# A change to a kernel

A Trainium2 kernel in raw Bass. Each change is traced through the code before it is run; then its result is given, and at the end why.

## The inputs

From the reference program:

~~~python
kernel_name = 'mk_gnn_preln_d2_gnn_r32_e559c8'
~~~

The reference program's inputs, by name, type and shape:

~~~text
x: float32 [512, 1024]
src: int32 [8192]
dst: int32 [8192]
edge_weight: float32 [8192]
L0_gnn_W_hh: float32 [2048, 1024]
L0_gnn_b_hh: float32 [1024]
L0_gnn_W_oo: float32 [2048, 1024]
L0_gnn_b_oo: float32 [1024]
L0_gnn_W_ho: float32 [2048, 1024]
L0_gnn_b_ho: float32 [1024]
L0_gnn_W_a: float32 [1024, 1]
L0_gnn_b_a: float32 [1]
L0_gnn_W_hn: float32 [2048, 1024]
L0_gnn_b_hn: float32 [1024]
L0_gnn_W_on: float32 [2048, 1024]
L0_gnn_b_on: float32 [1024]
L1_gnn_W: float32 [1024, 1024]
L1_gnn_b: float32 [1024]
~~~

## The kernel

This version passes the check below. Parts that the changes do not touch are left out, as marked.

~~~python
from contextlib import ExitStack
import concourse.bass as bass
from concourse import mybir
from concourse.alu_op_type import AluOpType as ALU
ACT = mybir.ActivationFunctionType
AX = mybir.AxisListType
F32, F32R, BF16, F16 = mybir.dt.float32, mybir.dt.float32r, mybir.dt.bfloat16, mybir.dt.float16
F8, U8, I32 = mybir.dt.float8e4, mybir.dt.uint8, mybir.dt.int32
P = 128
EPS = 1e-5
TINY = 1e-30
BIG = float(2 ** 20)
MARK = 64.0
# ... lines 14 to 19 stand in the diff
    runs.append((T - first, TILE_OO, first - TILE_OO))
    runs.append((T - TILE_OO, TILE_HH, TILE_OO - TILE_HH))
    runs.append((T - TILE_HH, 0, TILE_HH))
    return runs
class Step:
    def __init__(self, eng, sem):
        self.eng, self.sem, self.n = eng, sem, 0
    def __call__(self, ins):
        self.n += 1
        ins.then_inc(self.sem, 1)
        self.eng.wait_ge(self.sem, self.n)
def build(nc, x, src, dst, edge_w, W_hh, b_hh, W_oo, b_oo, W_ho, b_ho, W_a, b_a, W_hn, b_hn, W_on, b_on,
          W_1, b_1, out):
    N, D = x.shape
    E = src.shape[0]
    B, K, T = N // P, D // P, E // P
    H = D // 2
    CT = 8
    NC = T // CT
    CE = CT * P
    RUNS = tile_order(T)
    TE = T - TILE_HH
    kind_of = lambda i: 0 if i < T - TILE_OO else 1
    kinds = [(W_ho, b_ho), (W_oo, b_oo)]
    UNITS = 2 * len(kinds)
    C_TOP = K * UNITS
    C_HH = C_TOP + 2 * K
    C_BOT = C_HH + 2 * K
# ... lines 48 to 53 stand in the diff
        elif C_HH <= c < C_BOT:
            w, row = W_hh, (c - C_HH) * P
        elif c < C_L1:
            bottom = c >= C_BOT
            q, k = (c - (C_BOT if bottom else C_TOP)) // K, c % K
            w, row = (W_hn if bool(q) != bottom else W_on), bottom * D + k * P
        else:
            w, row = W_1, (c - C_L1) * P
        return w[row:row + P, :]
    with ExitStack() as ctx:
        place = [(nc.sbuf_base + 31) // 32 * 32]
        size = {F32: 4, F32R: 4, I32: 4, BF16: 2, F16: 2, U8: 1}
        def sb(name, shape, dt, over=None):
            n = size[dt]
            for d in shape[1:]:
                n *= d
            at = place[0] if over is None else over
            t = nc.alloc_sbuf_tensor_at(name, shape, dt, offset=at)
            if over is None:
                place[0] += (n + 31) // 32 * 32
                assert place[0] <= nc.sbuf_usable_end, (name, place[0])
            return t, at
        def sem(name):
            return ctx.enter_context(nc.semaphore(name))
        banks = ctx.enter_context(nc.psum_tensor("banks", [P, 8 * H], F32))
        bank = [banks[:, i * H:(i + 1) * H] for i in range(8)]
        xf, at = sb("xf", [P, B, D], F32)
        STAGE = 8
        stage, _ = sb("stage", [P, STAGE, H], F32, over=at)
        fT_hi, _ = sb("fT_hi", [P, K, N], F32R)
        fT_lo, _ = sb("fT_lo", [P, K, N], F32R)
        SLOTS = 4
        w_raw, at = sb("w_raw", [P, SLOTS, D], F32)
        out_stage, _ = sb("out_stage", [P, 8, H], F32, over=at)
        w_hi, at = sb("w_hi", [P, 4, D], F32R)
        w_lo, _ = sb("w_lo", [P, 4, D], F32R)
        RING = 4
        pair_size = 2 * (3 + 1) * N * 2
        pick_dst = [sb(f"pick_dst{r}", [P, 2, 3, N], BF16, over=at + r * pair_size)[0] for r in range(RING)]
        pick_src = [sb(f"pick_src{r}", [P, 2, N], BF16, over=at + r * pair_size + 2 * 3 * N * 2)[0]
                    for r in range(RING)]
        member, at = sb("member", [P, B, E], U8)
        hn_hi, _ = sb("hn_hi", [P, B, D], F32R, over=at)
# ... lines 97 to 108 stand in the diff
        masked, _ = sb("masked", [P, CE], U8)
        lift, at = sb("lift", [P, CE], F32)
        tally, _ = sb("tally", [P, E // 2], U8, over=at)
        ids_row, _ = sb("ids_row", [T, 2, P], I32, over=at)
        ids_rowf, _ = sb("ids_rowf", [T, 3, P], F32, over=at + 2 * P * 4)
        e_part, at_e = sb("e_part", [P, 3, T], F32)
        pair_row, _ = sb("pair_row", [1, 3, T // 2], F32, over=at_e)
        nibble, _ = sb("nibble", [1, T // 8, 4], F32, over=at_e + 3 * T // 2 * 4)
        ident, _ = sb("ident", [P, P], F32)
        node_no, _ = sb("node_no", [P, N], F16)
# ... lines 119 to 124 stand in the diff
        tile_lo, _ = sb("tile_lo", [T, 2], F32)
        pair_word, _ = sb("pair_word", [1, T // 8], I32)
        w_col, at = sb("w_col", [P, T, 4], BF16)
        part16, _ = sb("part16", [P, T], BF16)
        rest, _ = sb("rest", [P, T], F32, over=at)
        at_w = at
# ... lines 131 to 136 stand in the diff
        ba_rep, _ = sb("ba_rep", [P, 1], F32)
        ones_f, _ = sb("ones_f", [P, 1], F32)
        nhalf, _ = sb("nhalf", [P, B], F32)
        stats, _ = sb("stats", [P, B, 2, 6], F32)
        mv, _ = sb("mv", [P, B, 2], F32)
        veps, _ = sb("veps", [P, B], F32)
        rstd, _ = sb("rstd", [P, B], F32)
        count, _ = sb("count", [P, B, 2], F32)
        cmax, _ = sb("cmax", [P, B, NC], F32)
        deg_in, _ = sb("deg_in", [P, B], F32)
        deg_out, _ = sb("deg_out", [P, B], F32)
        wsum, _ = sb("wsum", [P, B], F32)
        w_out, _ = sb("w_out", [P, B], F32)
        f_dst, _ = sb("f_dst", [P, B], F32)
        f_src, _ = sb("f_src", [P, B], F32)
        rden, _ = sb("rden", [P, B], F32)
        mx, _ = sb("mx", [P, B], F32)
        mrest, _ = sb("mrest", [P, B], F32)
# ... lines 155 to 160 stand in the diff
        words_ready = sem("words_ready"); x_in = [sem(f"x_in{b}") for b in range(B)]
        ids_in = sem("ids_in"); wa_in = sem("wa_in")
        dst_in = [sem(f"dst_in{s}") for s in range(REPS)]
        bias_in = [sem(f"bias_in{s}") for s in range(2)]
        w_in = [sem(f"w_in{s}") for s in range(SLOTS)]
        stored = [sem(f"stored{s}") for s in range(STAGE)]
        row_in = [sem(f"row_in{s}") for s in range(ROWS)]
        hi_done = sem("hi_done"); lo_done = sem("lo_done"); chunk_used = sem("chunk_used")
        bank_done = sem("bank_done"); evac = sem("evac")
# ... lines 170 to 173 left out
        fT_hi_done = sem("fT_hi_done"); fT_lo_done = sem("fT_lo_done")
        member_done = sem("member_done"); count_done = sem("count_done"); edge_done = sem("edge_done")
# ... lines 176 to 181 left out
        hn_hi_done = sem("hn_hi_done"); hn_lo_done = sem("hn_lo_done")
        z_done = sem("z_done"); x_again = sem("x_again")
        x2_step = sem("x2_step"); t_ready = sem("t_ready"); out_ready = sem("out_ready")
# ... lines 185 to 193 stand in the diff
                else:
                    eng.wait_ge(bank_done, before + max(j, 1))
            elif unit == TOP:
                if j in (1, 7):
                    eng.wait_ge(chunk_used, first + (2 * K if j == 1 else K))
                else:
                    eng.wait_ge(bank_done, before + (j - 1 if j > 1 else 6))
            elif j == (3 if unit == HH else 7):
# ... lines 202 to 223 stand in the diff
        def send_lift(eng, c):
            eng.wait_ge(lift_ready, c + 1)
            for a in range(0, P, 32):
                eng.dma_start(lift_row[c, :, a:a + 32], liftT[a:a + CT, c % 2, :]).then_inc(lift_out, 16)
        def fetch_lift(eng, c):
            eng.wait_ge(lift_out, 16 * 4 * (c + 1))
            eng.wait_ge(count_done, 2 * B)
            if c >= 1:
                eng.wait_ge(max_done, B * c)
            eng.dma_start(lift[:, :], lift_row[c].rearrange("t p -> (t p)").partition_broadcast(P)).then_inc(lift_in, 16)
        block = ctx.enter_context(nc.Block())
        AB = ((0, 0), (0, 1), (1, 0))
        fT, wS, hn, adjT = (fT_hi, fT_lo), (w_hi, w_lo), (hn_hi, hn_lo), (adjT_hi, adjT_lo)
        @block.sync
        def _(sp):
            for b in range(B):
                sp.dma_start(xf[:, b, :], x[b * P:(b + 1) * P, :]).then_inc(x_in[b], 16)
            for a, arr in enumerate((src, dst, edge_w)):
                tgt = ids_row[:, a, :] if a < 2 else ids_rowf[:, a, :]
                for i0, t0, n in RUNS:
                    sp.dma_start(tgt[i0:i0 + n], arr[t0 * P:(t0 + n) * P].rearrange("(t p) -> t p", p=P)).then_inc(ids_in, 16)
# ... lines 245 to 251 stand in the diff
            for c in range(SLOTS):
                load(c)
            sp.dma_start(wa_rep[:, :], W_a.rearrange("d o -> (d o)").partition_broadcast(P)).then_inc(wa_in, 16)
            sp.dma_start(ba_rep[:, :], b_a.partition_broadcast(P)).then_inc(wa_in, 16)
            load_bias(0, b_ho)
# ... lines 257 to 273 stand in the diff
                load(c)
            sp.wait_ge(evac, 8 * UNITS + 8)
            load_bias(4, b_hh)
            for c in range(C_HH + LEAD, C_BOT + SLOTS):
                load(c)
            for c in range(SP_LIFT, NC):
                send_lift(sp, c)
                fetch_lift(sp, c)
            sp.wait_ge(me_done, 1)
            load_bias(5, b_1)
            sp.dma_start(hf[:, :, :], h_row.rearrange("(b p) d -> p b d", p=P)).then_inc(h_back, 16)
            sp.wait_ge(hn_lo_done, B)
            for c in range(C_BOT + SLOTS, C_BOT + K):
                load(c)
            for b in range(B):
                sp.dma_start(hf[:, b, :], x[b * P:(b + 1) * P, :]).then_inc(x_again, 16)
            for c in range(C_BOT + K, C_END):
                load(c)
            for j in range(8):
                m, n = j // 2, j % 2
                sp.wait_ge(out_ready, j + 1)
                sp.dma_start(out[m * P:(m + 1) * P, n * H:(n + 1) * H], out_stage[:, j, :]).then_inc(out_stored, 16)
            sp.wait_ge(out_stored, 16 * 8)
        @block.gpsimd
        def _(pool):
# ... lines 299 to 301 left out
            pool.iota(node_id[:, :], [[P, B]], base=0, channel_multiplier=1,
# ... lines 303 to 307 left out
            pool.affine_select(out=ident[:, :], in_=ident[:, :], compare_op=ALU.not_equal, fill=1.0, base=0,
                               pattern=[[-1, P]], channel_multiplier=1).then_inc(consts, 1)
            pool.wait_ge(consts, 6)
            def power(n, dst_t, src_t, ready, done):
                pool.wait_ge(ready, n)
# ... lines 313 to 341 stand in the diff
                pool.wait_ge(adj_done, T // 2 + pair - (RING - 1))
                t = 2 * pair
                pool.tensor_scalar(pick_src[pair % RING][:, 0, :], node_no[:, :], ids_f[:, 0, t:t + 1], None,
# ... lines 345 to 348 left out
        def _(act):
            def dst_rep_load(c):
                i0 = c * CT
                for p0, t0, n in RUNS:
                    a, z = max(i0, p0), min(i0 + CT, p0 + n)
                    if a < z:
                        t = t0 + a - p0
                        act.dma_start(dst_rep[:, c % REPS, (a - i0) * P:(z - i0) * P],
                                      dst[t * P:(t + z - a) * P].partition_broadcast(P)).then_inc(dst_in[c % REPS], 16)
            def hi(c):
                act.wait_ge(w_in[c % SLOTS], 16 * (c // SLOTS + 1))
                if c >= 4:
                    act.wait_ge(chunk_used, c - 3)
                act.activation(w_hi[:, c % 4, :], w_raw[:, c % SLOTS, :], ACT.Copy).then_inc(hi_done, 1)
# ... lines 363 to 367 left out
            for f in range(K):
                act.wait_ge(hT_ready, f + 1)
                act.activation(fT_hi[:, f, :], bank[f][:, :], ACT.Copy).then_inc(fT_hi_done, 1)
            hi(2)
# ... lines 372 to 385 stand in the diff
                if half or b:
                    act.wait_ge(count_done, half * B + b)
                act.activation(tally[:, :], member[:, b, half * (E // 2):(half + 1) * (E // 2)], ACT.Copy,
                               accum_out=count[:, b, half:half + 1]).then_inc(count_done, 1)
            def high_of_edges(side):
                for g in range(K // 2):
                    act.wait_ge(hhT_ready, side * (K // 2) + g + 1)
                    act.activation(fT_hi[:, 2 * g:2 * g + 2, side * 2 * P:(side + 1) * 2 * P],
                                   bank[4 + g].rearrange("p (f e) -> p f e", f=2), ACT.Copy).then_inc(hh_hi_done, 1)
            sends = {after: c for c, after in enumerate(SEND_AFTER)}
            fetches = {after: c for c, after in enumerate(FETCH_AFTER)}
            for c in range(4, C_BOT):
                if c == C_HH + 4:
                    act.wait_ge(chunk_used, C_HH)
                    high_of_edges(0)
# ... lines 401 to 412 stand in the diff
                    count_nodes(1, c - 20)
                if c in sends:
                    send_lift(act, sends[c])
# ... lines 416 to 418 left out
            def pick(pair, tiles, first_pair):
                slot = pair % RING
# ... lines 421 to 428 left out
                part = pick_src[slot][:, tiles[0]:2, :]
                act.activation(part, part.bitcast(F16), ACT.Relu, bias=ones_f[:, 0:1], scale=-1.0).then_inc(odd_ready, 1)
            for pair in range(T // 2):
                if pair == 0:
                    act.wait_ge(hh_logits, TILE_HH)
# ... lines 434 to 439 left out
            for s in range(B):
                act.wait_ge(adjT_done, s + 1)
                act.activation(adjwT[:, s, :], bank[4 + s][:, :], ACT.Copy).then_inc(adjwT_ready, 1)
            for pair in range(EARLY, T // 2):
                pick(pair, (1,), T // 2)
                if pair % CT == CT - 1:
                    act.wait_ge(h_back, 16)
                    b = pair // CT
                    act.activation(hn_hi[:, b, :], hf[:, b, :], ACT.Copy).then_inc(hn_hi_done, 1)
            for s in range(B):
                act.wait_ge(adjT_done, B + s + 1)
                act.activation(adjT_hi[:, s, :], bank[4 + s][:, :], ACT.Copy).then_inc(adjT_hi_done, 1)
            for c in range(C_BOT, C_BOT + 4):
                hi(c)
            for f in range(K):
                act.wait_ge(z_done, f + 1)
                act.activation(fT_hi[:, f, :], bank[f][:, :], ACT.Copy).then_inc(fT_hi_done, 1)
            act.wait_ge(adjwT_ready, B)
            for s in range(B):
                act.activation(adjT_hi[:, s, :], adjwT[:, s, :], ACT.Copy).then_inc(adjT_hi_done, 1)
# ... lines 460 to 466 left out
            for f in range(K):
                act.wait_ge(z_done, K + f + 1)
                act.activation(fT_hi[:, f, :], bank[f][:, :], ACT.Copy).then_inc(fT_hi_done, 1)
# ... lines 470 to 472 left out
        def _(dve):
            step = Step(dve, own)
            def build_member(c, b):
                if b == 0:
                    dve.wait_ge(dst_in[c % REPS], 16 * dst_loads(c))
                ins = dve.tensor_scalar(member[:, b, c * CE:(c + 1) * CE], dst_rep[:, c % REPS, :],
                                        node_id[:, b:b + 1], MARK, ALU.is_equal, ALU.mult)
                if b == B - 1:
                    ins.then_inc(member_done, 1)
# ... lines 482 to 496 left out
            def lo(c):
                dve.wait_ge(hi_done, c + 1)
                if c >= 4:
                    dve.wait_ge(chunk_used, c - 3)
                dve.tensor_tensor(w_lo[:, c % 4, :], w_raw[:, c % SLOTS, :], w_hi[:, c % 4, :].bitcast(F32), ALU.subtract
                                  ).then_inc(lo_done, 1)
            norm_stats(range(B), x_in)
            dve.tensor_scalar(veps[:, :], mv[:, :, 1], EPS, None, ALU.add).then_inc(var_ready, 1)
            lo(0)
            dve.wait_ge(rstd_ready, 1)
            for b in range(B):
                dve.tensor_scalar(xf[:, b, :], xf[:, b, :], mv[:, b, 0:1], rstd[:, b:b + 1], ALU.subtract,
                                  ALU.mult).then_inc(h_pre, 1)
            dve.wait_ge(ids_in, 16 * 3 * len(RUNS))
            step(dve.tensor_copy(ids_rowf[:, 0:2, :], ids_row[:, 0:2, :]))
            dve.wait_ge(consts, 6)
            block_no = ids_row[:, 0, :].bitcast(F32)
            step(dve.tensor_scalar(block_no, ids_rowf[:, 1, :], float(P), None, ALU.is_ge))
            for b in range(2, B):
                step(dve.scalar_tensor_tensor(block_no, ids_rowf[:, 1, :], float(b * P), block_no, ALU.is_ge, ALU.add))
            dve.tensor_reduce(tile_lo[:, 0:1], block_no, AX.X, ALU.min)
# ... lines 518 to 523 stand in the diff
                    "o (p r) -> o p r", r=2), AX.X, op))
            for k in range(4):
                ins = dve.memset(nibble[:, :, k:k + 1], float(16 ** k))
            step(ins)
            step(dve.scalar_tensor_tensor(pair_row[:, 2, :], pair_row[:, 1, :], 4.0, pair_row[:, 0, :], ALU.mult, ALU.add))
            step(dve.tensor_tensor(nibble[:, :, :], nibble[:, :, :], pair_row[:, 2, :].rearrange("o (w k) -> o w k", k=4),
                                   ALU.mult))
            step(dve.tensor_reduce(pair_row[:, 0, 0:T // 8], nibble[:, :, :], AX.X, ALU.add))
            dve.tensor_copy(pair_word[:, :], pair_row[:, 0, 0:T // 8]).then_inc(words_ready, 1)
            def split3(parts, whole, n):
                src_ap = whole
                for k in range(3):
                    step(dve.tensor_copy(part16[:, :], src_ap))
                    step(dve.tensor_copy(parts[:, k, :], part16[:, :]))
                    if k < 2:
                        step(dve.tensor_tensor(rest[:, :], src_ap, parts[:, k, :], ALU.subtract))
                        src_ap = rest[:, :]
            for f in range(K):
# ... lines 542 to 559 stand in the diff
                dve.transpose(liftT[:, c % 2, :], lifted[:, c % 2, :]).then_inc(lift_ready, 1)
            def chunk_max(c):
                dve.wait_ge(lift_in, 16 * (c + 1))
                for b in range(B):
                    if c or b:
# ... lines 565 to 577 stand in the diff
            for c in range(1, 4):
                lo(c)
            split3(w_part, ids_f[:, 2, :], T)
            dve.memset(w_col[:, :, 0:1], 1.0)
            step(dve.tensor_copy(w_col[:, :, 1:4], w_part.rearrange("p k t -> p t k")))
            step(dve.memset(lifted[:, :, :], 0.0))
            dve.wait_ge(words_ready, 1)
            dve.wait_ge(wa_in, 32)
            def keep_top(banks):
                for j in banks:
                    m, n = j // 2, j % 2
                    bank_ready(dve, TOP, j)
                    dve.tensor_tensor(xf[:, m, n * H:(n + 1) * H], bank[j][:, :],
                                      bias[:, 0 if m < BLOCK_H else 1, n * H:(n + 1) * H], ALU.add).then_inc(evac, 1)
            def low_of_edges(side):
                for g in range(K // 2):
                    dve.wait_ge(hh_hi_done, side * (K // 2) + g + 1)
                    part = (slice(None), slice(2 * g, 2 * g + 2), slice(side * 2 * P, (side + 1) * 2 * P))
                    dve.tensor_tensor(fT_lo[part], bank[4 + g].rearrange("p (f e) -> p f e", f=2),
                                      fT_hi[part].bitcast(F32), ALU.subtract).then_inc(hh_lo_done, 1)
            lifts = {after: c for c, after in enumerate(LIFT_AFTER)}
            maxes = {after: c for c, after in enumerate(MAX_AFTER)}
# ... lines 600 to 613 stand in the diff
                    step(dve.tensor_reduce(deg_in[:, :], count[:, :, :], AX.X, ALU.add))
                if c == C_TOP + 11:
# ... lines 616 to 622 stand in the diff
                    low_of_edges(0)
                if c == C_HH + 7:
                    low_of_edges(1)
                if c in lifts:
# ... lines 627 to 629 left out
            dve.wait_ge(bias_in[0], 48)
            for r in range(TILE_HH):
# ... lines 632 to 636 left out
                dve.scalar_tensor_tensor(h_edge[:, 0, r, :], h_edge[:, 0, r, :], 0.0, wa_rep[:, :], ALU.max, ALU.mult,
                                         accum_out=logit[:, TE + r:TE + r + 1]).then_inc(hh_logits, 1)
            def spread(word, pair, parts, first_pair):
                k, slot = pair % 4, pair % RING
# ... lines 641 to 643 left out
                with dve.Fori(lo_b, hi_b + 1) as b:
                    for r in range(2):
                        t = pair * 2 + r
                        dve.scalar_tensor_tensor(pick_dst[slot][:, r, :, bass.ds(b * P, P)],
                                                 node_no[:, None, bass.ds(b * P, P)].broadcast_to([P, 3, P]),
                                                 ids_f[:, 1, t:t + 1], parts[:, :, t:t + 1].broadcast_to([P, 3, P]),
                                                 ALU.is_equal, ALU.mult)
                dve.memset(pair_end[:, first_pair + pair:first_pair + pair + 1], 0.0).then_inc(pair_ready, 1)
# ... lines 652 to 658 stand in the diff
                    spread(words[pair // 4], pair, w_part, 0)
                if t == TE - 2:
                    chunk_max(6)
            chunk_max(7)
            dve.wait_ge(max_done, B * NC)
            step(dve.tensor_reduce(mx[:, :], cmax[:, :, :], AX.X, ALU.max))
# ... lines 665 to 685 left out
            dve.tensor_tensor(w_out[:, :], mrest[:, :], deg_out[:, :], ALU.mult).then_inc(wdeg_ready, 1)
            dve.wait_ge(fac_ready, 1)
            for b in range(B):
                dve.tensor_scalar(adj[:, b, :], bank[b][:, :], f_dst[:, b:b + 1], None, ALU.mult).then_inc(adj_ready, 1)
# ... lines 690 to 692 left out
            dve.tensor_tensor(me[:, :], rest[:, :], lb[:, :], ALU.subtract).then_inc(arg_ready, 1)
# ... lines 694 to 708 left out
            for b in range(B):
                dve.tensor_scalar(adj[:, b, :], bank[b][:, :], rden[:, b:b + 1], None, ALU.mult).then_inc(adj_ready, 1)
            def low_of(dst_t, s, psum, hi_t, hi_sem, hi_n, done):
                dve.wait_ge(hi_sem, hi_n)
                dve.tensor_tensor(dst_t[:, s, :], psum, hi_t[:, s, :].bitcast(F32), ALU.subtract).then_inc(done, 1)
# ... lines 714 to 725 left out
            def second_x(m):
                for n in range(2):
# ... lines 728 to 730 left out
                    dve.scalar_tensor_tensor(xf[:, m, a:z], xf[:, m, a:z], 0.0, hf[:, m, a:z], ALU.max,
                                             ALU.add).then_inc(x2_step, 1)
                dve.wait_ge(x2_step, 2 * m + 2)
                norm_stats((m,))
            def root(m):
                dve.tensor_scalar(veps[:, :], mv[:, :, 1], EPS, None, ALU.add).then_inc(var_ready, 1)
            def second_h(m):
                dve.wait_ge(rstd_ready, 2 + m)
                step(dve.tensor_tensor(rstd[:, m:m + 1], rstd[:, m:m + 1], f_src[:, m:m + 1], ALU.mult))
                dve.tensor_scalar(hf[:, m, :], xf[:, m, :], mv[:, m, 0:1], rstd[:, m:m + 1], ALU.subtract,
                                  ALU.mult).then_inc(h_pre, 1)
# ... lines 742 to 762 left out
            dve.wait_ge(bias_in[1], 48)
            for j in range(8):
# ... lines 765 to 768 left out
                dve.scalar_tensor_tensor(out_stage[:, j, :], out_stage[:, j, :], 0.0, xf[:, m, a:z], ALU.max,
                                         ALU.add).then_inc(out_ready, 1)
        @block.tensor
        def _(pe):
# ... lines 773 to 784 left out
                        ins.then_inc(hT_ready, 1)
            pe.wait_ge(words_ready, 1)
            pe.wait_ge(ids_ready, 1)
# ... lines 788 to 798 stand in the diff
                    for p, (a, b) in enumerate(AB):
                        ins = pe.matmul(bank[j][:, :], fT[a][:, k, m * P:(m + 1) * P],
                                        wS[b][:, slot, n * H:(n + 1) * H],
                                        start=(k == 0 and p == 0), stop=(k == K - 1 and p == 2))
                    if k == K - 1 and j != banks[-1]:
# ... lines 804 to 812 stand in the diff
                chunk(C_TOP + k, k, k % 4, range(2, 8), 8 * UNITS - 8)
            for k in range(K):
                chunk(C_TOP + K + k, k, k % 4, range(2), 8 * UNITS - 8)
            def transpose_edges(side):
                for r in range(TILE_HH):
                    pe.wait_ge(hh_in[side][r], 16)
                for g in range(K // 2):
                    if side == 0:
                        pe.wait_ge(evac, 8 * UNITS + g + 3)
# ... lines 822 to 830 left out
            pe.wait_ge(evac, 8 * UNITS + 8)
            for k in range(2 * K):
                if k == K - 2:
                    transpose_edges(1)
                side = k // K
                pe.wait_ge(hh_lo_done, side * (K // 2) + (k % K) // 2 + 1)
                pe.wait_ge(lo_done, C_HH + k + 1)
                for j in range(2 * TILE_HH):
# ... lines 839 to 843 left out
                    if k == 2 * K - 1 and j < 2 * TILE_HH - 1:
                        ins.then_inc(bank_done, 1)
                ins.then_inc(chunk_used, 1)
# ... lines 847 to 858 left out
            def adj_sum(first_pair, deg):
                for pair in range(T // 2):
                    k, slot = pair % 4, pair % RING
# ... lines 862 to 887 left out
            pe.wait_ge(hh_logits, TILE_HH)
# ... lines 889 to 920 left out
            def products(c0, blocks):
                banks = range(2 * blocks[0], 2 * blocks[-1] + 2)
                for k in range(K // 2):
                    chunk(c0 + k, k, k % 4, banks, None)
                for m in blocks:
                    for k in range(K // 2, K):
                        if m == blocks[0]:
                            pe.wait_ge(lo_done, c0 + k + 1)
                        for n in range(2):
# ... lines 930 to 933 left out
                            if k == K - 1 and 2 * m + n != banks[-1]:
                                ins.then_inc(bank_done, 1)
                        if m == blocks[-1]:
                            ins.then_inc(chunk_used, 1)
            features(range(B), 0, 0, True)
            pe.wait_ge(fT_lo_done, 2 * K)
# ... lines 940 to 944 left out
            pe.wait_ge(fT_lo_done, 3 * K)
# ... lines 946 to 964 left out
~~~

## The check

Each version is built for the chip and then run in the instruction-level simulator with its race detector on. The run must end, and the outputs must be finite and agree with the reference within bounds. A version can fail by a data race, a semaphore race, a deadlock, NaN or inf, wrong values, a read of memory that it has not written, or a refusal by the build. The simulator fills memory that was never written with NaN and refuses most reads of bytes that still belong to an earlier tile.

## Change 1, to the kernel above

~~~diff
--- before.py
+++ after.py
@@ -14,6 +14,7 @@
 MARK_F8 = 2.0
 TILE_HH, TILE_OO = 2, 12
 BLOCK_H = 1
+EARLY_TILES = 16
 def tile_order(T):
     first = 16
     runs = [(0, first, T - first)]
@@ -48,6 +49,10 @@
     C_L1 = C_BOT + 2 * K
     C_END = C_L1 + K
     def chunk_rows(c):
+        if c < 2 * K:
+            q, half, side = c % 4, c // K, (c // 4) % 2
+            row = side * D + 2 * q * P
+            return W_ho[row:row + 2 * P, half * H:(half + 1) * H].rearrange("(k p) d -> p k d", k=2)
         if c < C_TOP:
             u, k = c // K, c % K
             w, row = kinds[u // 2][0], (u % 2) * D + k * P
@@ -97,12 +102,12 @@
         hn_lo, _ = sb("hn_lo", [P, B, D], F32R, over=at + B * D * 4)
         hf, _ = sb("hf", [P, B, D], F32, over=at + 2 * B * D * 4)
         adjwT, _ = sb("adjwT", [P, B, N], F32, over=at + 3 * B * D * 4)
-        ROWS, REPS = 5, 6
+        ROWS, REPS = 5, 4
         rows, at = sb("rows", [P, ROWS, 2, D], F32)
-        dst_rep, _ = sb("dst_rep", [P, REPS, CE], I32, over=at)
         adjT_hi, _ = sb("adjT_hi", [P, B, N], F32R, over=at + ROWS * 2 * D * 4 - 2 * B * N * 4)
         adjT_lo, _ = sb("adjT_lo", [P, B, N], F32R, over=at + ROWS * 2 * D * 4 - B * N * 4)
         h_edge, at = sb("h_edge", [P, 2, TILE_HH, D], F32)
+        dst_rep, _ = sb("dst_rep", [P, REPS, CE], I32, over=at)
         adj, _ = sb("adj", [P, B, N], F32, over=at)
         wa_rep, _ = sb("wa_rep", [P, D], F32)
         bias, at = sb("bias", [P, 2, D], F32)
@@ -119,6 +124,7 @@
         zeros, _ = sb("zeros", [P, P], BF16)
         ids_f, _ = sb("ids_f", [P, 3, T], F32)
         ids_i, _ = sb("ids_i", [P, 2, T], I32)
+        ids_right, _ = sb("ids_right", [P, 2, EARLY_TILES], I32)
         node_id, _ = sb("node_id", [P, B], F32)
         w_part, _ = sb("w_part", [P, 3, T], F32, over=at_e)
         pair_end, _ = sb("pair_end", [P, T], BF16)
@@ -131,6 +137,7 @@
         logit, at = sb("logit", [P, T], F32)
         ex, _ = sb("ex", [P, T], F32, over=at)
         lb, _ = sb("lb", [P, T], F32)
+        logit2, _ = sb("logit2", [P, EARLY_TILES], F32)
         lifted, _ = sb("lifted", [P, 2, 32], F32)
         liftT, _ = sb("liftT", [P, 2, 32], F32)
         me, _ = sb("me", [P, T], F32, over=at_w + T * 4)
@@ -155,6 +162,7 @@
         mpart, _ = sb("mpart", [P, B, 3], BF16)
         table = [[nc.dram_tensor(f"table{k}{s}", [N, D], F32, kind="Internal").ap() for s in range(2)]
                  for k in range(3)]
+        table_left = [nc.dram_tensor(f"table_left{s}", [N, H], F32, kind="Internal").ap() for s in range(2)]
         h_row = nc.dram_tensor("h_row", [N, D], F32, kind="Internal").ap()
         lift_row = nc.dram_tensor("lift_row", [NC, CT, P], F32, kind="Internal").ap()
         h_out = sem("h_out"); hh_in = [[sem(f"hh_in{side}{r}") for r in range(TILE_HH)] for side in range(2)]; hhT_ready = sem("hhT_ready"); hh_hi_done = sem("hh_hi_done"); hh_lo_done = sem("hh_lo_done"); hh_logits = sem("hh_logits"); h_back = sem("h_back")
@@ -185,9 +193,16 @@
         out_stored = sem("out_stored")
         TOP, HH, BOT, L1 = UNITS, UNITS + 1, UNITS + 2, UNITS + 3
         first_chunk = {TOP: C_TOP, HH: C_HH, BOT: C_BOT, L1: C_L1}
-        done_before = {TOP: 7 * UNITS, HH: 7 * UNITS + 6, BOT: 7 * UNITS + 9, L1: 7 * UNITS + 15}
+        in_halves = 4 * 3
+        in_units = in_halves + 7 * (UNITS - 2)
+        done_before = {TOP: in_units, HH: in_units + 6, BOT: in_units + 9, L1: in_units + 15}
+        def half_ready(eng, part, m):
+            if m == B - 1:
+                eng.wait_ge(chunk_used, 4 * (part + 1))
+            else:
+                eng.wait_ge(bank_done, 3 * part + m + 1)
         def bank_ready(eng, unit, j):
-            first, before = first_chunk.get(unit, K * unit), done_before.get(unit, 7 * unit)
+            first, before = first_chunk.get(unit, K * unit), done_before.get(unit, in_halves + 7 * (unit - 2))
             if unit == BOT:
                 if j in (1, 7):
                     eng.wait_ge(chunk_used, first + (K if j == 1 else 2 * K))
@@ -202,22 +217,28 @@
                 eng.wait_ge(chunk_used, first + (2 * K if unit == HH else K))
             else:
                 eng.wait_ge(bank_done, before + j + 1)
-        MIX = 48
-        EDGES_BY = [0] * C_BOT
-        for c in range(20, C_BOT):
-            if c < 28:
-                n = 2 * (c - 19)
-            elif c < 36:
-                n = 16 + min(2 * (c - 27), 13 + (c - 34))
+        MIX, WHOLE = 48, 2
+        JOBS = [(i, 0) for i in range(EARLY_TILES)]
+        for i in range(EARLY_TILES):
+            JOBS += [(i, 1), (EARLY_TILES + i, WHOLE)]
+        JOBS += [(i, WHOLE) for i in range(2 * EARLY_TILES, TE)]
+        JOBS_MIX = MIX + EARLY_TILES
+        last_job = {i: n for n, (i, part) in enumerate(JOBS)}
+        JOBS_BY = [0] * C_BOT
+        for c in range(13, C_BOT):
+            if c < 22:
+                n = min(2 * (c - 12), EARLY_TILES)
+            elif c < 38:
+                n = EARLY_TILES + 2 * (c - 21)
             elif c < C_HH:
-                n = 30 + min(c - 35, 10)
+                n = 48 + (c - 37)
             else:
-                n = min(40 + (c - C_HH + 1) // 2, MIX)
-            EDGES_BY[c] = n
-        LIFT_AFTER = (24, 28, 33, 38, 46, C_HH + 15)
-        SEND_AFTER = (26, 30, 34, 40, 47, C_HH + 15)
-        FETCH_AFTER = (27, 31, 36, 42, C_HH, C_HH + 15)
-        MAX_AFTER = (29, 34, 38, 45, C_HH + 8)
+                n = min(58 + (c - C_HH + 1) // 2, JOBS_MIX)
+            JOBS_BY[c] = n
+        LIFT_AFTER = (30, 38, 40, 42, 50, C_HH + 15)
+        SEND_AFTER = (32, 40, 42, 45, 51, C_HH + 15)
+        FETCH_AFTER = (33, 41, 44, 47, C_HH + 5, C_HH + 15)
+        MAX_AFTER = (35, 43, 46, C_HH + 1, C_HH + 10)
         def pairs_after(i):
             return range(2 * i, 2 * i + 2) if i < TE - MIX - 1 else range(2 * i, T // 2)
         SP_LIFT = 6
@@ -245,7 +266,10 @@
             def load(c):
                 if c >= SLOTS:
                     sp.wait_ge(lo_done, c - SLOTS + 1)
-                sp.dma_start(w_raw[:, c % SLOTS, :], chunk_rows(c)).then_inc(w_in[c % SLOTS], 16)
+                to = w_raw[:, c % SLOTS, :]
+                if c < 2 * K:
+                    to = to.rearrange("p (k d) -> p k d", k=2)
+                sp.dma_start(to, chunk_rows(c)).then_inc(w_in[c % SLOTS], 16)
             def load_bias(n, vec):
                 sp.dma_start(bias[:, n % 2, :], vec.partition_broadcast(P)).then_inc(bias_in[n % 2], 16)
             LEAD = 7
@@ -257,17 +281,30 @@
             load_bias(1, b_oo)
             sp.wait_ge(h_ready, B)
             sp.dma_start(h_row.rearrange("(b p) d -> p b d", p=P), xf[:, :, :]).then_inc(h_out, 16)
-            for c in range(SLOTS, K + LEAD):
+            for c in range(SLOTS, 4 + LEAD):
                 load(c)
-            for u in range(UNITS):
+            for part in range(4):
+                for m in range(B):
+                    e = B * part + m
+                    sp.wait_ge(evac, e + 1)
+                    half = part // 2
+                    sp.dma_start(table[0][part % 2][m * P:(m + 1) * P, half * H:(half + 1) * H],
+                                 stage[:, e % STAGE, :]).then_inc(stored[e % STAGE], 16)
+                    if half == 0:
+                        sp.dma_start(table_left[part][m * P:(m + 1) * P, :],
+                                     stage[:, e % STAGE, :]).then_inc(stored[e % STAGE], 16)
+                for c in range(4 * (part + 1) + LEAD, 4 * (part + 2) + LEAD if part < 3 else 3 * K + LEAD):
+                    load(c)
+            load_bias(2, b_hn)
+            for u in range(2, UNITS):
                 for j in range(8):
                     e = 8 * u + j
                     sp.wait_ge(evac, e + 1)
                     m, n = j // 2, j % 2
                     sp.dma_start(table[u // 2][u % 2][m * P:(m + 1) * P, n * H:(n + 1) * H],
                                  stage[:, e % STAGE, :]).then_inc(stored[e % STAGE], 16)
-                if u % 2 == 1:
-                    load_bias(2 + u // 2, (b_hn, b_on)[u // 2])
+                if u == UNITS - 1:
+                    load_bias(3, b_on)
                 for c in range(K * (u + 1) + LEAD, K * (u + 2) + LEAD):
                     load(c)
             for c in range(C_TOP + LEAD + K, C_HH + LEAD):
@@ -313,29 +350,41 @@
                 pool.tensor_tensor(dst_t[:, :], src_t[:, :], nhalf[:, :], ALU.pow).then_inc(done, 1)
             power(1, rstd, veps, var_ready, rstd_ready)
             pool.wait_ge(ids_ready, 1)
-            def fetch(i):
-                kind, slot = kind_of(i), i % ROWS
-                if i >= ROWS:
-                    pool.wait_ge(edge_done, i - ROWS + 1)
+            def fetch(n):
+                i, part = JOBS[n]
+                kind, slot = kind_of(i), n % ROWS
+                cols = slice(0, D) if part == WHOLE else slice(part * H, (part + 1) * H)
+                if n >= ROWS:
+                    pool.wait_ge(edge_done, n - ROWS + 1)
                 for side in range(2):
-                    pool.indirect_dma_start(out=rows[:, slot, side, :], out_offset=None, in_=table[kind][side],
-                                            in_offset=bass.IndirectOffsetOnAxis(ap=ids_i[:, side, i:i + 1], axis=0)
+                    rows_of, ids = table[kind][side], ids_i[:, side, i:i + 1]
+                    if part == 0:
+                        rows_of = table_left[side]
+                    elif part == 1:
+                        rows_of, ids = rows_of.rearrange("n (h d) -> (n h) d", h=2), ids_right[:, side, i:i + 1]
+                    pool.indirect_dma_start(out=rows[:, slot, side, cols], out_offset=None, in_=rows_of,
+                                            in_offset=bass.IndirectOffsetOnAxis(ap=ids, axis=0)
                                             ).then_inc(row_in[slot], 16)
-            def tables_stored(kind):
+            def tables_stored(times):
                 for s in range(STAGE):
-                    pool.wait_ge(stored[s], 16 * 2 * (kind + 1))
-            pool.wait_ge(h_out, 16)
-            for side in range(2):
-                for r in range(TILE_HH):
-                    i = TE + r
-                    pool.indirect_dma_start(out=h_edge[:, side, r, :], out_offset=None, in_=h_row,
-                                            in_offset=bass.IndirectOffsetOnAxis(ap=ids_i[:, side, i:i + 1], axis=0)
-                                            ).then_inc(hh_in[side][r], 16)
-            tables_stored(0)
-            for i in range(TE):
-                if i and kind_of(i) != kind_of(i - 1):
-                    tables_stored(kind_of(i))
-                fetch(i)
+                    pool.wait_ge(stored[s], 16 * (times + 1))
+            def fetch_h_edges():
+                pool.wait_ge(h_out, 16)
+                pool.wait_ge(member_done, NC)
+                for side in range(2):
+                    for r in range(TILE_HH):
+                        i = TE + r
+                        pool.indirect_dma_start(out=h_edge[:, side, r, :], out_offset=None, in_=h_row,
+                                                in_offset=bass.IndirectOffsetOnAxis(ap=ids_i[:, side, i:i + 1], axis=0)
+                                                ).then_inc(hh_in[side][r], 16)
+            for n, (i, part) in enumerate(JOBS):
+                times = 2 * (kind_of(i) + 1) if part else 1
+                if n == 0 or times != stored_times:
+                    tables_stored(times)
+                    stored_times = times
+                if n == 3 * EARLY_TILES:
+                    fetch_h_edges()
+                fetch(n)
             power(1, f_dst, wsum, wsum_ready, fac_ready)
             power(1, f_src, w_out, wdeg_ready, fac_ready)
             for pair in range(T // 2):
@@ -372,14 +421,22 @@
             for c in range(REPS):
                 dst_rep_load(c)
             hi(3)
+            def evacuate_half(part):
+                if part == 0:
+                    act.wait_ge(h_out, 16)
+                else:
+                    act.wait_ge(evac, B * part)
+                for m in range(B):
+                    e = B * part + m
+                    half_ready(act, part, m)
+                    if e >= STAGE:
+                        act.wait_ge(stored[e % STAGE], 16 * (e // STAGE + 1))
+                    act.activation(stage[:, e % STAGE, :], bank[m][:, :], ACT.Copy).then_inc(evac, 1)
             def evacuate(u):
-                if u == 0:
-                    act.wait_ge(h_out, 16)
                 for j in range(8):
                     e = 8 * u + j
                     bank_ready(act, u, j)
-                    if e >= STAGE:
-                        act.wait_ge(stored[e % STAGE], 16 * (e // STAGE))
+                    act.wait_ge(stored[e % STAGE], 16 * (e // STAGE + 1))
                     act.activation(stage[:, e % STAGE, :], bank[j][:, :], ACT.Copy).then_inc(evac, 1)
             def count_nodes(half, b):
                 act.wait_ge(member_done, (half + 1) * NC // 2)
@@ -401,12 +458,13 @@
                 if c == C_HH + 8:
                     high_of_edges(1)
                 hi(c)
-                if c == 11:
-                    for r in range(REPS, NC):
-                        act.wait_ge(member_done, r - REPS + 1)
-                        dst_rep_load(r)
-                if c in (11, 27):
-                    evacuate((c - 11) // K)
+                if 5 <= c < 5 + NC - REPS:
+                    act.wait_ge(member_done, c - 4)
+                    dst_rep_load(c - 1)
+                if c in (7, 15):
+                    evacuate_half(c // 4 - 1)
+                if c == 27:
+                    evacuate(2)
                 if c in (15, 16, 17, 18):
                     count_nodes(0, c - 15)
                 if c in (20, 21, 22, 23):
@@ -518,6 +576,7 @@
             dve.tensor_reduce(tile_lo[:, 1:2], block_no, AX.X, ALU.max).then_inc(idsf_ready, 1)
             dve.wait_ge(idsT_ready, 1)
             step(dve.tensor_copy(ids_f[:, :, :], bank[K - 1][:, 0:3 * T].rearrange("p (a t) -> p a t", a=3)))
+            dve.tensor_scalar(ids_right[:, :, :], ids_f[:, 0:2, 0:EARLY_TILES], 2.0, 1.0, ALU.mult, ALU.add)
             dve.tensor_copy(ids_i[:, :, :], ids_f[:, 0:2, :]).then_inc(ids_ready, 1)
             for k, op in enumerate((ALU.min, ALU.max)):
                 step(dve.tensor_reduce(pair_row[:, k, :], bank[K - 1][0:1, (3 + k) * T:(4 + k) * T].rearrange(
@@ -542,18 +601,24 @@
                 dve.wait_ge(fT_hi_done, f + 1)
                 dve.tensor_tensor(fT_lo[:, f, :], bank[f][:, :], fT_hi[:, f, :].bitcast(F32), ALU.subtract
                                   ).then_inc(fT_lo_done, 1)
-            def edge(i):
-                r = i % ROWS
-                dve.wait_ge(row_in[r], (i // ROWS + 1) * 32)
-                step(dve.tensor_tensor(rows[:, r, 0, :], rows[:, r, 0, :], rows[:, r, 1, :], ALU.add))
-                dve.scalar_tensor_tensor(rows[:, r, 0, :], rows[:, r, 0, :], 0.0, wa_rep[:, :], ALU.max, ALU.mult,
-                                         accum_out=logit[:, i:i + 1]).then_inc(edge_done, 1)
+            def edge(n):
+                i, part = JOBS[n]
+                r = n % ROWS
+                cols = slice(0, D) if part == WHOLE else slice(part * H, (part + 1) * H)
+                to = logit2[:, i:i + 1] if part == 1 else logit[:, i:i + 1]
+                dve.wait_ge(row_in[r], (n // ROWS + 1) * 32)
+                step(dve.tensor_tensor(rows[:, r, 0, cols], rows[:, r, 0, cols], rows[:, r, 1, cols], ALU.add))
+                dve.scalar_tensor_tensor(rows[:, r, 0, cols], rows[:, r, 0, cols], 0.0, wa_rep[:, cols], ALU.max, ALU.mult,
+                                         accum_out=to).then_inc(edge_done, 1)
             def lift_chunk(c):
                 a, z = c * CT, (c + 1) * CT
-                dve.wait_ge(edge_done, min(z, TE))
+                dve.wait_ge(edge_done, max(last_job[i] for i in range(a, min(z, TE))) + 1)
                 if c == NC - 1:
                     dve.wait_ge(hh_logits, TILE_HH)
-                step(dve.tensor_scalar(lb[:, a:z], logit[:, a:z], ba_rep[:, 0:1], None, ALU.add))
+                if a < EARLY_TILES:
+                    step(dve.scalar_tensor_tensor(lb[:, a:z], logit[:, a:z], ba_rep[:, 0:1], logit2[:, a:z], ALU.add, ALU.add))
+                else:
+                    step(dve.tensor_scalar(lb[:, a:z], logit[:, a:z], ba_rep[:, 0:1], None, ALU.add))
                 step(dve.tensor_scalar(lifted[:, c % 2, 0:CT], lb[:, a:z], BIG, None, ALU.add))
                 if c >= 2:
                     dve.wait_ge(lift_out, 16 * 4 * (c - 1))
@@ -565,13 +630,25 @@
                         dve.wait_ge(max_done, B * c + b)
                     dve.tensor_tensor_reduce(masked[:, :], lift[:, :], member[:, b, c * CE:(c + 1) * CE], 1.0 / MARK, 0.0,
                                              ALU.mult, ALU.max, cmax[:, b, c:c + 1]).then_inc(max_done, 1)
+            def evacuate_half(part):
+                dve.wait_ge(bias_in[0], 16)
+                dve.wait_ge(h_out, 16)
+                dve.wait_ge(evac, B * part)
+                n = part // 2
+                for m in range(B):
+                    e = B * part + m
+                    half_ready(dve, part, m)
+                    if e >= STAGE:
+                        dve.wait_ge(stored[e % STAGE], 16 * (e // STAGE + 1))
+                    dve.tensor_tensor(stage[:, e % STAGE, :], bank[B + m][:, :], bias[:, 0, n * H:(n + 1) * H],
+                                      ALU.add).then_inc(evac, 1)
             def evacuate(u):
                 kind = u // 2
                 dve.wait_ge(bias_in[kind % 2], 16 * (kind // 2 + 1))
                 for j in range(8):
                     e = 8 * u + j
                     bank_ready(dve, u, j)
-                    dve.wait_ge(stored[e % STAGE], 16 * (e // STAGE))
+                    dve.wait_ge(stored[e % STAGE], 16 * (e // STAGE + 1))
                     n = j % 2
                     dve.tensor_tensor(stage[:, e % STAGE, :], bank[j][:, :], bias[:, kind % 2, n * H:(n + 1) * H],
                                       ALU.add).then_inc(evac, 1)
@@ -600,14 +677,14 @@
             done = 0
             for c in range(4, C_BOT):
                 lo(c)
-                if c < 20:
-                    for part in (2 * (c - 4), 2 * (c - 4) + 1):
-                        build_member(part // B, part % B)
-                for i in range(done, EDGES_BY[c]):
-                    edge(i)
-                done = max(done, EDGES_BY[c])
-                if c == 19:
-                    evacuate(1)
+                if c < 4 + NC:
+                    for b in range(B):
+                        build_member(c - 4, b)
+                if c in (11, 19):
+                    evacuate_half(c // 4 - 1)
+                for n in range(done, JOBS_BY[c]):
+                    edge(n)
+                done = max(done, JOBS_BY[c])
                 if c == 35:
                     evacuate(3)
                     dve.wait_ge(count_done, 2 * B)
@@ -616,7 +693,7 @@
                     dve.wait_ge(bias_in[1], 32)
                     dve.wait_ge(bias_in[0], 32)
                     for s in range(STAGE):
-                        dve.wait_ge(stored[s], 16 * UNITS)
+                        dve.wait_ge(stored[s], 16 * (UNITS + 1))
                     keep_top(range(2, 8))
                 if c == C_HH + 3:
                     keep_top(range(2))
@@ -652,7 +729,7 @@
             words = [dve.value_load(pair_word[0:1, q:q + 1], min_val=0, max_val=16 ** 4 - 1) for q in range(T // 8)]
             chunk_max(5)
             for t in range(MIX, TE):
-                edge(t)
+                edge(EARLY_TILES + t)
                 if t % CT == CT - 1 or t == TE - 1:
                     lift_chunk(t // CT)
                 for pair in pairs_after(t - MIX):
@@ -788,11 +865,9 @@
             for b in range(B):
                 ins = pe.transpose(bank[K - 1][:, b * P:(b + 1) * P], xf[:, b, (K - 1) * P:K * P], ident[:, :])
             ins.then_inc(hT_ready, 1)
-            def chunk(c, k, slot, banks, evac_wait, first=False):
+            def chunk(c, k, slot, banks, evac_wait):
                 pe.wait_ge(lo_done, c + 1)
                 for j in banks:
-                    if first and k == 0:
-                        pe.wait_ge(fT_lo_done, j + 1)
                     if k == 0 and evac_wait is not None:
                         pe.wait_ge(evac, evac_wait + (j + 1))
                     m, n = j // 2, j % 2
@@ -804,9 +879,27 @@
                         ins.then_inc(bank_done, 1)
                 ins.then_inc(chunk_used, 1)
             ALL = range(8)
-            for k in range(K):
-                chunk(k, k, k % 4, ALL, None, first=True)
-            with pe.Fori(1, UNITS) as u:
+            def half_chunk(part, q):
+                c, base = 4 * part + q, B * (part % 2)
+                pe.wait_ge(lo_done, c + 1)
+                for i in range(2):
+                    k = 2 * q + i
+                    if part == 0:
+                        pe.wait_ge(fT_lo_done, max(B, k + 1))
+                    for m in range(B):
+                        if part >= 2 and k == 0:
+                            pe.wait_ge(evac, B * (part - 2) + m + 1)
+                        for p, (a, b) in enumerate(AB):
+                            ins = pe.matmul(bank[base + m][:, :], fT[a][:, k, m * P:(m + 1) * P],
+                                            wS[b][:, c % 4, i * H:(i + 1) * H],
+                                            start=(k == 0 and p == 0), stop=(k == K - 1 and p == 2))
+                        if k == K - 1 and m < B - 1:
+                            ins.then_inc(bank_done, 1)
+                ins.then_inc(chunk_used, 1)
+            for part in range(4):
+                for q in range(4):
+                    half_chunk(part, q)
+            for u in range(2, UNITS):
                 for k in range(K):
                     chunk(u * K + k, k, k % 4, ALL, u * 8 - 8)
             for k in range(K):
~~~

### Trace

**1. The hunks, in order.**
- `EARLY_TILES = 16` is added. `chunk_rows` gives chunks 0..15 two 128-row blocks of half the columns of `W_ho`.
- `REPS` goes from 6 to 4, and `dst_rep` moves from `rows` onto `h_edge`.
- New: `ids_right`, `logit2`, DRAM `table_left`.
- `done_before`, `half_ready`, `bank_ready`: new `bank_done` counts.
- `JOBS`, `JOBS_BY` and the four `*_AFTER` lists.
- SP: reshaped loads, stores by part, double `stored` increments, moved `load_bias`.
- Pool: `fetch(n)` by job, `tables_stored(times)`, later `fetch_h_edges`.
- ACT: `evacuate_half` for parts 0 and 2, `evacuate(2)`, spread `dst_rep_load`.
- DVE: `ids_right`, `edge(n)`, `lift_chunk`, `evacuate_half` for parts 1 and 3, member building, `stored` wait.
- PE: `half_chunk`, and a Python loop over units 2 and 3.

**2. Sizes.** Eight banks of H fp32 give H=512, D=1024, K=8. N=512 and B=4. The old member loop makes 32 parts, so NC=8, T=64, E=8192, TE=62. UNITS=4, C_TOP=32, C_HH=48, C_BOT=64.

**3. Does SBUF still fit?**
- Six 16 KiB buffers make 98304 bytes. `member` 32768 brings 131072, `rows` 40960 brings 172032, `h_edge` 16384 brings 188416, `wa_rep` 4096 and `bias` 8192 bring 200704, `masked` 1024 and `lift` 4096 bring 205824.
- `e_part` through `ids_i` (768+512+1024+256+768+512) brings 209664; `ids_right` 128 gives 209792.
- `node_id`, `pair_end`, `tile_lo`, `pair_word`, `w_col`, `part16`, `logit`, `lb` add 1376, giving 211168. `logit2` adds 64; `lifted` and `liftT` add 512, giving 211744.
- The remaining small ones add 864, giving 212608.

The Trainium skill's SBUF page puts usable space at about 208 KiB, which is 212992. That leaves 384 bytes, less `nc.sbuf_base`, whose value is not printed. Growth is 192 bytes. It fits with a small base.

**4. Is `dst_rep` safe over `h_edge`?** 4·1024·4 = 16384 bytes, exactly `h_edge`. The Pool writes `h_edge` only after `pool.wait_ge(member_done, NC)`, which follows all reads of `dst_rep`. Slot reuse: ACT at c=5 waits `member_done` 1 and loads chunk 4 into slot 0; at c=8 it waits 4 and loads chunk 7 into slot 3. DVE builds member chunk c-4 after `lo(c)`, so chunk 3 comes at c=7, before ACT's c=8 wait needs anything later. `dst_loads` is left out. The overlay is ordered.

**5. Half-chunk arithmetic.** Chunk c=4·part+q reads rows `side*D + 2*q*P`, rearranged to [P,2,512] into a reshaped `w_raw` slot. PE uses `wS[b][:, c % 4, i*H:(i+1)*H]` with k=2q+i. For c=13: part 3, q=1, half 1, side 1, rows D+256, k=2,3. This agrees, and the store goes to `table[0][part % 2]` at column `half*H`. DVE's odd parts are side 1 and add the bias; the even parts add none, as in the old units 0 and 1.

**6. PSUM reuse.** Parts 0 and 2 use banks 0..3, parts 1 and 3 banks 4..7. Part 0 waits `fT_lo_done` max(4,k+1), so banks 0..3 have been read; by part 1 it has reached 8. Part 2 waits `evac` m+1, part 3 waits 4+m+1. Unit 2 waits 8+j+1: j=0 needs 9 (part 2's bank 0), j=7 needs 16 (part 3's bank 7). Each bank has its own `start`, so no open group shares a zero region.

**7. `bank_done`, `chunk_used`, `evac`.** Each part gives 3 `bank_done` and 4 `chunk_used`; totals are 12 and 16. Unit 2 starts at 12, unit 3 at 19, TOP at 26 = `in_units`. ACT and DVE both raise `evac`, but each part waits `evac >= B*part`, and unit 2's first `bank_done` follows PE's wait for 16. No mixed increments meet one of these waits.

**8. `stored`.** Slots e=0..7 get 32 (two DMAs), then 48, 64, 80. The waits `16*(e // STAGE + 1)` are 32 at e=8, 48 at 16, 64 at 24; TOP waits 80. The next DMA on a slot is issued only after an evacuation that waited for the full count, so early engine increments cannot fill it. The skill's DMA page warns of just that, and here every wait is for the full issued sum. The Pool's times 1, 2, 4 ask 32, 48, 80, matching left halves, whole kind 0, and kind 1.

**9. The right-half gather.** Index 2·id+1 into `"n (h d) -> (n h) d"` lands on the right half of row id. `ids_right` is written before the DVE copy that raises `ids_ready`. DVE is strict FIFO, and the file already lets a last increment cover `tile_lo` and the `nibble` memsets. The values are small integers, exact in fp32.

**10. Job counts.** JOBS has 16+32+30 = 78. Job 64 is tile 48, so `edge(EARLY_TILES + t)` from t=48 is right. Lift needs: chunk 0 asks 31 at c=30 (34 done); chunk 1 asks 47 at c=38 (49); chunk 2 asks 32 at 40; chunk 3 asks 48 at 42 (53); chunk 4 asks 56 at 50 (59); chunk 5 asks 64 at 63 (64). DVE never waits for its own future. Chunks 0 and 1 add `logit2[:, 0:16]`, all written by part-1 jobs; the sum of halves equals the old sum.

**11. Is there a cycle around the early stores?**
- SP loads to chunk 10 first, enough for ACT's part 0 at c=7. It then stores part 0 and loads to 14, enough for DVE's part 1 at c=11, and to 18 for ACT's part 2 at c=15. Load(18) needs `lo_done` 15, so DVE must pass edge(0) at c=13, whose stores SP issued earlier.
- Then to 22 for DVE's part 3 at c=19. DVE's c=22 needs `stored` 48; those stores precede load(23). Loads to 30 cover ACT's c=27, to 38 DVE's c=35.

No cycle there. `load_bias(2)` follows `evac` 16, after the last read of the old `bias[0]`.

**12. Lift, send, fetch, max.** Chunk 0: lift 30, send 32, fetch 33, max 35. Chunk 1: 38, 40, 41, 43. Chunk 2: 40, 42, 44, 46; its fetch needs max 1 from DVE 43. Chunk 3: 42, 45, 47, 49. Chunk 4: 50, 51, 53, 58. Chunk 5: 63, 63, 63. Each send follows the previous fetch on ACT, which waited for the full `lift_out`, so DVE's `lift_out` waits cannot be met by mixed sends. ACT 52's `high_of_edges(0)` needs `keep_top` at DVE 51, reachable because ACT 51's send needs only DVE 50.

**13. `fetch_h_edges` at n=48.** Fetch 47 needs `edge_done` 43, reached by c=35. DVE's edge(48) comes at c=38 and the Pool waits only for `h_out` and `member_done`. PE's wait for `hh_in` is after TOP, so nothing upstream hangs.

**14. Weighing.** No printed line shows a fault. The riskiest new access is the Pool's write of `h_edge` over `dst_rep`, closed by `pool.wait_ge(member_done, NC)`. Residual risk lies in the tight SBUF margin and the left-out `dst_loads`. The forecast is that the version passes.

Verdict before the run: it passes the check (chance of passing: 83 in 100).

### Result

The version passed the check. It also gave the right result on a Trainium2 chip.

## Why change 1 passed

A near version failed with a semaphore race:

~~~text
SemaphoreRace: Activation (I-1374) waits for semaphore $162 lift_out >= 192, which can be met by Activation (I-1357) (incremented it to 144), Activation (I-1358) (incremented it to 160), Activation (I-1359) (incremented it to 176), Activation (I-1360) (incremented it to 192) and also by Activation (I-1368) (incremented it to 208), Activation (I-1369) (incremented it to 224), Activation (I-1370) (incremented it to 240), Activation (I-1371) (incremented it to 256): on hardware the wait may pass after either.
~~~

From that version to this one (the hunks that bear on the fault; 11 others are left out):

~~~diff
--- before.py
+++ after.py
@@ -236,5 +237,5 @@
             JOBS_BY[c] = n
         LIFT_AFTER = (30, 38, 40, 42, 50, C_HH + 15)
-        SEND_AFTER = (32, 40, 42, 44, 51, C_HH + 15)
+        SEND_AFTER = (32, 40, 42, 45, 51, C_HH + 15)
         FETCH_AFTER = (33, 41, 44, 47, C_HH + 5, C_HH + 15)
         MAX_AFTER = (35, 43, 46, C_HH + 1, C_HH + 10)
~~~

The change retimes the lift pipeline, and its most fragile place is the single semaphore `lift_out`, shared by every chunk. `fetch_lift(2)` waits for 16·4·3 = 192. That count proves that send 2 has landed only if send 3's increments are ordered after the wait or after send 2's increments.

The code keeps this with `SEND_AFTER = (32, 40, 42, 45, 51, C_HH + 15)` against `FETCH_AFTER = (33, 41, 44, 47, C_HH + 5, C_HH + 15)`. On ACT each fetch, with its full wait, comes before the next send: 33 before 40, 41 before 42, 44 before 45, 47 before 51, 53 before 63.

The near version had send 3 at 44, the same trip as fetch 2, and a trip sends before it fetches. Its message shows this: I-1357 to I-1360 raise `lift_out` to 192, I-1368 to I-1371 raise it to 256, and only then I-1374 waits for 192.

The message states the deciding rule. The DMA skill page gives the hardware reason: engines finish independently, so a later DMA's early increments can fill an earlier count. Moving 44 to 45 removes that pair. The 11 other hunks that differ are not printed; what they alone would give is not run.

The trace in hindsight. The forecast was right. Step 12 decided it: it listed send 3 at 45 after fetch 2 at 44 and stated that "Each send follows the previous fetch on ACT". It drew the conclusion for DVE's waits; the same order also protects the fetch's own wait of 192, the one in the near version's message. Step 14 named another access, `h_edge` over `dst_rep`, as the riskiest; that one is ordered too.

One detail of step 12 is false by the printed lines: ACT 52's `high_of_edges(0)` does not need the `keep_top` at DVE 51. PE's `transpose_edges(0)` waits for `evac` at `8 * UNITS + g + 3`, that is 35 to 38, which `keep_top(range(2, 8))` gives at DVE 43. The step's conclusion, that nothing hangs there, stands. Recounted and correct: 212608 bytes, 78 jobs, `stored` 32/48/64/80, `in_units` 26.

The pass settles the doubts left in steps 3 and 4: the SBUF layout stays within `nc.sbuf_usable_end`, and the left-out `dst_loads` agrees with the four slots. The fetch's place within a trip rested on left-out lines; the message's instruction order supports it.

To carry over. When a change moves sends and fetches that count on one shared DMA semaphore, list them in issue order, including two in the same loop trip, and check that the next DMAs that raise it are ordered after each wait for an earlier total, or after the increments which that wait counts.
